# A change to a kernel

A Trainium2 kernel in raw Bass. Each change is traced through the code before it is run; then its result is given, and at the end why.

## The inputs

From the reference program:

~~~python
kernel_name = 'mk_perceiver_d1_seqx_r2_a2e981'
~~~

The reference program's inputs, by name, type and shape:

~~~text
x: float32 [2, 128, 2048]
ctx_4096: float32 [2, 2048, 2048]
L0_xattn_x1_scale: float32 [1]
L0_xattn_x1_zp: float32 [1]
L0_xattn_x2_scale: float32 [1]
L0_xattn_x2_zp: float32 [1]
L0_attn_attn_qkvw: float32 [2048, 6144]
L0_attn_attn_qkvb: float32 [6144]
L0_attn_attn_ow: float32 [2048, 2048]
L0_attn_attn_ob: float32 [2048]
L0_ffn_W_base: float32 [2048, 2048]
L0_ffn_b_base: float32 [2048]
L0_ffn_W_router: float32 [8, 2048]
L0_ffn_A: float32 [8, 16, 2048]
L0_ffn_B: float32 [8, 2048, 16]
~~~

## The kernel

This version passes the check below. Parts that the changes do not touch are left out, as marked.

~~~python
import concourse.bass as bass
from concourse import mybir
from contextlib import ExitStack
B, T, D = 2, 128, 2048
P = 128
HEADS, HD = 32, 64
EXPERTS, RANK = 8, 16
LORA_SCALING = 32.0 / RANK
EPS = 1e-5
KT = D // P
COLS = 512
CH = D // COLS
PIECES = 4
KP = KT // PIECES
PIECE = KP * COLS
GROUPS = HEADS * HD // COLS
TILES = COLS // P
AW = EXPERTS * RANK + EXPERTS
SCALE = HD ** -0.5
ROUND = 1.5 * 2.0 ** 23
QMAX = 255.0
BASE16 = 1024.0
CTX_PIECES = B * CH * PIECES
CTX_SLOTS = 2 * PIECES
HALF_FROM = CTX_PIECES - 2
OW0 = 3 * GROUPS
BASE0 = OW0 + CH
LORA = BASE0 + 1
def perceiver_layer(nc, x_in, ctx_pieces, quant_in, qkv_pieces, qk_bias_in, v_bias_in, ow_pieces, ob_in,
                    base_pieces, base_bias_in, aw_pieces, expert_b_in, out):
    fp32, f32r, fp16, u32 = mybir.dt.float32, mybir.dt.float32r, mybir.dt.float16, mybir.dt.uint32
    u8 = mybir.dt.uint8
    ALU = mybir.AluOpType
    ACT = mybir.ActivationFunctionType
    AX = mybir.AxisListType
    ctx = ExitStack()
    with ctx:
        def sb(name, shape, dt=fp32):
            return ctx.enter_context(nc.sbuf_tensor(name, shape, dt))
        def sem(name):
            return ctx.enter_context(nc.semaphore(name))
        x = sb("x", [P, B, D])
        xT = sb("xT", [P, KT, 2, B * T], f32r)
        xT_hi, xT_lo = xT[:, :, 0, :], xT[:, :, 1, :]
        attT_hi = sb("attT_hi", [P, KT, B * T], f32r)
        attT_lo = sb("attT_lo", [P, KT, B * T], f32r)
        raw = sb("raw", [P, PIECES, PIECE])
        hwT_hi, hwT_lo = (attT_lo[:, i, :] for i in range(2))
        expert_b_hi, expert_b_lo = (attT_hi[:, i * KT // 2:(i + 1) * KT // 2, :].rearrange("p k t -> p (k t)")
                                    for i in range(2))
        with nc.sbuf_tensor("ctx_raw", [P, CTX_SLOTS, PIECE], fp32) as ctx_raw:
            pass
        w_hi = sb("w_hi", [P, PIECES, PIECE], f32r)
        w_lo = sb("w_lo", [P, PIECES, PIECE], f32r)
        group = sb("group", [P, 3, 1024])
        qT = group[:, 0, :].rearrange("p (t n) -> p t n", t=TILES)
        kT = group[:, 1, :].rearrange("p (t n) -> p t n", t=TILES)
        v = group[:, 2, :].rearrange("p (b n) -> p b n", b=B)
        xn = group[:, 0:2, :].rearrange("p a n -> p (a n)")
        xq = group[:, 2, :].bitcast(fp16)
        xq_bytes = group[:, 0, 0:D // 4].bitcast(u8)
        soft = sb("soft", [P, 4, COLS])
        probs = soft[:, 0:2, :]
        probsT = soft[:, 2:4, :]
        xqT = soft[:, :, :].rearrange("p a n -> p (a n)").bitcast(fp16).rearrange(
            "p (b k t) -> p b k t", b=B, k=KT)
        h_part = soft[:, 0, :]
        h = soft[:, 1, :]
        rows = sb("rows", [P, 2, D])
        ctx_q = rows[:, :, :].rearrange("p a n -> p (a n)").bitcast(fp16).rearrange(
            "p (s n) -> p s n", s=PIECES)
        ctx_bytes = rows[:, :, :].rearrange("p a n -> p (a n)").bitcast(u8).rearrange(
            "p (s n two) -> p s n two", s=PIECES, two=2)
        expert_b = rows[:, 1, :]
        ident = sb("ident", [P, P])
        ident_h = sb("ident_h", [P, P], fp16)
        ones_h = sb("ones_h", [P, P], fp16)
        qk_bias = sb("qk_bias", [P, 2 * KT])
        quant = sb("quant", [P, 4])
        quant_col = sb("quant_col", [4, 1])
        quant_rows = sb("quant_rows", [4, P])
        inv_s1, inv_s2, centre, off1, off2, s12, col_scale, off12 = (sb(n, [P, 1]) for n in (
            "inv_s1", "inv_s2", "centre", "off1", "off2", "s12", "col_scale", "off12"))
        row_term = sb("row_term", [P, B])
        row_sum = sb("row_sum", [P, B])
        stats = sb("stats", [P, B, CH, 6])
        mean_var = sb("mean_var", [P, B, 2])
        var_eps, root, inv_root, better, rstd, xq_scale, xq_bias = (sb(n, [P, B]) for n in (
            "var_eps", "root", "inv_root", "better", "rstd", "xq_scale", "xq_bias"))
        row_max, neg_max, exp_sum, inv_sum = (sb(n, [P, 4, TILES]) for n in (
            "row_max", "neg_max", "exp_sum", "inv_sum"))
        expert_ids = sb("expert_ids", [P, EXPERTS])
        top_prob, route_exp, route_prob, one_hot, combine = (sb(n, [P, B, EXPERTS]) for n in (
            "top_prob", "route_exp", "route_prob", "one_hot", "combine"))
        top_id = sb("top_id", [P, B, EXPERTS], u32)
        top_idf = sb("top_idf", [P, B, EXPERTS])
        route_max, route_sum, route_inv, top2_sum, top2_inv = (sb(n, [P, B]) for n in (
            "route_max", "route_sum", "route_inv", "top2_sum", "top2_inv"))
        top2_weight = sb("top2_weight", [P, B, 2])
        ps = ctx.enter_context(nc.psum_tensor("ps", [P, 8, COLS], fp32))
        SET_A, SET_B = 0, 2
        SCORES, PROBST, ATT = 4, 6, 7
        x_in_done = [sem(f"x_in_done{b}") for b in range(B)]
        quant_in_done = sem("quant_in_done")
        quant_ones = sem("quant_ones")
        quant_spread = sem("quant_spread")
        quant_turned = sem("quant_turned")
        ident_ready = sem("ident_ready")
        qk_bias_done = sem("qk_bias_done")
        ctx_in = [sem(f"ctx_in{s}") for s in range(CTX_SLOTS)]
        ctx_half_in = [[sem(f"ctx_half_in{i}{h}") for h in range(2)] for i in range(2)]
        v0_in = [[sem(f"v0_in{j}{h}") for h in range(2)] for j in range(PIECES)]
        weights_in = [sem(f"weights_in{j}") for j in range(PIECES)]
        row_in = [sem(f"row_in{i}") for i in range(2)]
        constants = sem("constants")
        ident_zero = sem("ident_zero")
        setup = sem("setup")
        quant_ready = sem("quant_ready")
        root_arg, root_done = sem("root_arg"), sem("root_done")
        xq_affine = sem("xq_affine")
        xq_scaled = sem("xq_scaled")
        xq_ready = sem("xq_ready")
        xq_summed = sem("xq_summed")
        xq_turned = sem("xq_turned")
        xqT_ready = sem("xqT_ready")
        ctx_even = sem("ctx_even")
        ctx_odd = sem("ctx_odd")
        ctx_clear = sem("ctx_clear")
        ctx_used = sem("ctx_used")
        row_added = sem("row_added")
        x0_stats = sem("x0_stats")
        ctx_summed = sem("ctx_summed")
        sums_added = sem("sums_added")
        x1_ready = sem("x1_ready")
        x1_stats = sem("x1_stats")
        normalised = sem("normalised")
        xn_turned = sem("xn_turned")
        xT_hi_ready = sem("xT_hi_ready")
        xT_ready = sem("xT_ready")
        v0_half_ready = sem("v0_half_ready")
        w_hi_ready = sem("w_hi_ready")
        w_ready = sem("w_ready")
        w_used = sem("w_used")
        m0_done = sem("m0_done")
        qk_part = sem("qk_part")
        qk_stored = sem("qk_stored")
        k0_tile_done, k0_tile_part, k0_tile_stored = sem("k0_tile_done"), sem("k0_tile_part"), sem("k0_tile_stored")
        v_stored = sem("v_stored")
        scored = sem("scored")
        max_ready, neg_max_ready = sem("max_ready"), sem("neg_max_ready")
        exp_ready = sem("exp_ready")
        inv_sum_ready = sem("inv_sum_ready")
        probs_ready = sem("probs_ready")
        probs_turned = sem("probs_turned")
        probsT_ready = sem("probsT_ready")
        att_done = sem("att_done")
        att_hi_ready = sem("att_hi_ready")
        att_ready = sem("att_ready")
        bias_added = sem("bias_added")
        x2_ready = sem("x2_ready")
        x2_stats = sem("x2_stats")
        h_part_ready = sem("h_part_ready")
        h_ready = sem("h_ready")
        route_exps = sem("route_exps")
        route_arg = sem("route_arg")
        hw_ready = sem("hw_ready")
        hw_turned = sem("hw_turned")
        hwT_ready = sem("hwT_ready")
        expert_b_hi_ready = sem("expert_b_hi_ready")
        expert_b_ready = sem("expert_b_ready")
        out_summed = sem("out_summed")
        out_ready = sem("out_ready")
        stored = sem("stored")
        block = ctx.enter_context(nc.Block())
        def ctx_slot(c, j):
            return c % 2 * PIECES + j
        def ctx_bank(n):
            return SET_A if n % 2 else SET_B
        def half_of(half, width=PIECE):
            return slice(half * width // 2, (half + 1) * width // 2)
        def columns(n):
            return bass.ds(n * COLS, COLS)
        @block.sync
        def _(sp):
            sp.dma_start(x[:, 0, :], x_in[0, :, :]).then_inc(x_in_done[0], 16)
            def ctx_piece(c, slot):
                sp.dma_start(ctx_raw[:, slot, :], ctx_pieces[c, slot % PIECES, :, :]).then_inc(ctx_in[slot], 16)
            for slot in range(PIECES):
                ctx_piece(0, slot)
            sp.dma_start(x[:, 1, :], x_in[1, :, :]).then_inc(x_in_done[1], 16)
            for slot in range(PIECES, CTX_SLOTS):
                ctx_piece(1, slot)
            def slot_free(pair, slot):
                sp.wait_ge(ctx_odd if slot % 2 else ctx_even, (pair - 1) * PIECES + slot // 2 + 1)
            last_pair = B * CH // 2 - 1
            with sp.Fori(1, last_pair) as pair:
                for slot in range(CTX_SLOTS):
                    slot_free(pair, slot)
                    ctx_piece(2 * pair + slot // PIECES, slot)
            for slot in range(CTX_SLOTS):
                slot_free(last_pair, slot)
                if slot < CTX_SLOTS - 2:
                    ctx_piece(2 * last_pair + slot // PIECES, slot)
                else:
                    for half in range(2):
                        sp.dma_start(ctx_raw[:, slot, half_of(half)],
                                     ctx_pieces[B * CH - 1, slot % PIECES, :, half_of(half)])\
                          .then_inc(ctx_half_in[slot - CTX_SLOTS + 2][half], 16)
            def straight_piece(source, c, j):
                width = source.shape[-1] // 2
                for h in range(2):
                    part = slice(h * width, (h + 1) * width)
                    sp.dma_start(raw[:, j, part], source[c, j, :, part]).then_inc(weights_in[j], 16)
            def weight_piece(source, c, w, j):
                sp.wait_ge(w_ready, (w - 1) * PIECES + j + 1)
                straight_piece(source, c, j)
            for j in range(PIECES):
                for half in range(2):
                    sp.dma_start(raw[:, j, half_of(half)], qkv_pieces[0, j, :, half_of(half)]).then_inc(v0_in[j][half], 16)
            def halves_piece(c, w, i):
                pair, half = i // 2, i % 2
                sp.wait_ge(w_ready, (w - 1) * PIECES + i + 1)
                for h in range(2):
                    source = qkv_pieces[c, 2 * half + h, :, :].rearrange("p (k n) -> p k n", k=KP)
                    sp.dma_start(raw[:, i, h * PIECE // 2:(h + 1) * PIECE // 2].rearrange("p (k n) -> p k n", k=KP),
                                 source[:, :, pair * COLS // 2:(pair + 1) * COLS // 2]).then_inc(weights_in[i], 16)
            for i in range(PIECES):
                halves_piece(1, 1, i)
            sp.dma_start(qk_bias[:, :], qk_bias_in).then_inc(qk_bias_done, 16)
            for i in range(PIECES):
                halves_piece(2, 2, i)
            with sp.Fori(1, GROUPS) as g:
                for c in range(2):
                    for i in range(PIECES):
                        halves_piece(3 * g + c, 3 * g + c, i)
                for j in range(PIECES):
                    weight_piece(qkv_pieces, 3 * g + 2, 3 * g + 2, j)
            with sp.Fori(0, CH) as c:
                for j in range(PIECES):
                    weight_piece(ow_pieces, c, c + OW0, j)
            for j in range(PIECES):
                weight_piece(base_pieces, 0, BASE0, j)
            for j in range(PIECES):
                weight_piece(aw_pieces, 0, LORA, j)
            with sp.Fori(1, CH) as c:
                for j in range(PIECES):
                    weight_piece(base_pieces, c, c + LORA, j)
            for c in range(CH):
                for b in range(B):
                    sp.wait_ge(out_ready, 2 * c + b + 1)
                    sp.dma_start(out[b, :, c * COLS:(c + 1) * COLS], x[:, b, c * COLS:(c + 1) * COLS])\
                      .then_inc(stored, 16)
            sp.wait_ge(stored, 16 * CH * B)
        @block.gpsimd
        def _(pool):
            def make_ident(m, done):
                pool.affine_select(out=m[:, :], in_=m[:, :], compare_op=ALU.not_equal, fill=1.0, base=0,
                                   pattern=[[-1, P]], channel_multiplier=1).then_inc(done, 1)
            pool.memset(ident[:, :], 0.0).then_inc(ident_zero, 1)
            pool.memset(ident_h[:, :], 0.0).then_inc(ident_zero, 1)
            pool.wait_ge(ident_zero, 2)
            make_ident(ident, ident_ready)
            pool.memset(rows[:, :, :].rearrange("p a n -> p (a n)").bitcast(fp16), BASE16).then_inc(ctx_clear, 1)
            make_ident(ident_h, constants)
            pool.memset(ones_h[:, :], 1.0).then_inc(constants, 1)
            for e in range(EXPERTS):
                ins = pool.memset(expert_ids[:, e:e + 1], float(e))
            ins.then_inc(constants, 1)
            pool.wait_ge(ctx_used, CTX_PIECES)
            pool.wait_ge(w_hi_ready, PIECES)
            pool.dma_start(rows[:, 0, :], v_bias_in.partition_broadcast(P)).then_inc(row_in[0], 16)
            pool.wait_ge(w_used, PIECES)
            pool.dma_start(rows[:, 1, :], ob_in.partition_broadcast(P)).then_inc(row_in[1], 16)
            pool.wait_ge(row_in[1], 16)
            pool.wait_ge(normalised, B)
            pool.wait_ge(w_used, PIECES * (1 + 1))
            for b in range(B):
                pool.tensor_tensor(x[:, b, :], x[:, b, :], rows[:, 1, :], ALU.add).then_inc(bias_added, 1)
            pool.wait_ge(bias_added, B)
            pool.dma_start(expert_b, expert_b_in).then_inc(row_in[1], 16)
            pool.wait_ge(v_stored, B * GROUPS)
            pool.dma_start(rows[:, 0, :], base_bias_in.partition_broadcast(P)).then_inc(row_in[0], 16)
            pool.wait_ge(row_in[0], 32)
            pool.wait_ge(normalised, 2 * B)
            pool.wait_ge(hw_ready, B)
            for n in range(CH):
                for b in range(B):
                    xc = x[:, b, columns(n)]
                    pool.tensor_tensor(xc, xc, rows[:, 0, columns(n)], ALU.add).then_inc(bias_added, 1)
        @block.scalar
        def _(act):
            def ln_root(k, b):
                act.wait_ge(root_arg, k)
                act.activation(root[:, b:b + 1], var_eps[:, b:b + 1], ACT.Sqrt).then_inc(root_done, 1)
            def xq_scale_shift(b):
                act.wait_ge(xq_affine, b + 1)
                if b:
                    act.wait_ge(xq_ready, b)
                    act.wait_ge(xq_summed, b)
                act.activation(xq_bytes, x[:, b, :], ACT.Identity, scale=xq_scale[:, b:b + 1],
                               bias=xq_bias[:, b:b + 1]).then_inc(xq_scaled, 1)
            def xq_sums(b):
                act.wait_ge(xq_ready, b + 1)
                act.activation(xn, xq, ACT.Copy, accum_out=row_sum[:, b:b + 1]).then_inc(xq_summed, 1)
            def xq_copies(b):
                for i in range(2):
                    act.wait_ge(xq_turned, 2 * b + i + 1)
                    act.activation(xqT[:, b, 8 * i:8 * i + 8, :].rearrange("p k t -> p (k t)"),
                                   ps[:, 4 + 2 * b + i, :].bitcast(fp16), ACT.Copy).then_inc(xqT_ready, 1)
            def ctx_quantise(p):
                c, j = p // PIECES, p % PIECES
                act.wait_ge(ctx_in[ctx_slot(c, j)], 16 * (c // 2 + 1))
                if c:
                    act.wait_ge(ctx_used, p - PIECES + 1)
                else:
                    act.wait_ge(ctx_clear, 1)
                act.activation(ctx_bytes[:, j, :, 0], ctx_raw[:, ctx_slot(c, j), :], ACT.Identity,
                               scale=inv_s2[:, 0:1], bias=quant[:, 3:4]).then_inc(ctx_even, 1)
            def add_row_term(b):
                act.wait_ge(quant_ready, b + 2)
                act.activation(x[:, b, :], x[:, b, :], ACT.Identity, bias=row_term[:, b:b + 1]).then_inc(row_added, 1)
            def xT_round(k, b, tiles=range(4)):
                for i in tiles:
                    act.wait_ge(xn_turned, k + i + 1)
                    act.activation(xT_hi[:, 4 * i:4 * i + 4, b * T:(b + 1) * T],
                                   ps[:, 4 + i, :].rearrange("p (k t) -> p k t", k=4), ACT.Copy)\
                       .then_inc(xT_hi_ready, 1)
            act.dma_start(quant_col[:, :], quant_in.rearrange("(p o) -> p o", o=1)).then_inc(quant_in_done, 16)
            act.wait_ge(quant_ones, 1)
            act.wait_ge(quant_in_done, 16)
            act.activation(quant_rows[:, :], quant_rows[:, :], ACT.Copy, scale=quant_col[:, 0:1])\
               .then_inc(quant_spread, 1)
            act.wait_ge(quant_ready, 1)
            ln_root(1, 0)
            ctx_quantise(0)
            xq_scale_shift(0)
            ctx_quantise(2)
            xq_copies(0)
            xq_sums(0)
            ctx_quantise(4)
            ln_root(2, 1)
            ctx_quantise(6)
            add_row_term(0)
            xq_scale_shift(1)
            ctx_quantise(8)
            ctx_quantise(10)
            xq_sums(1)
            ctx_quantise(12)
            ctx_quantise(14)
            xq_copies(1)
            add_row_term(1)
            ctx_quantise(16)
            ctx_quantise(18)
            ln_root(3, 0)
            ctx_quantise(20)
            ctx_quantise(22)
            ctx_quantise(24)
            xT_round(0, 0)
            ctx_quantise(26)
            ctx_quantise(28)
            act.wait_ge(ctx_used, HALF_FROM - PIECES + 1)
            for half in range(2):
                act.wait_ge(ctx_half_in[0][half], 16)
                act.activation(ctx_bytes[:, 2, half_of(half), 0], ctx_raw[:, CTX_SLOTS - 2, half_of(half)], ACT.Identity,
                               scale=inv_s2[:, 0:1], bias=quant[:, 3:4]).then_inc(ctx_even, 1)
            def split_v0(j):
                act.wait_ge(v0_in[j][0], 16)
                act.activation(w_hi[:, j, half_of(0)], raw[:, j, half_of(0)], ACT.Copy).then_inc(v0_half_ready, 1)
                act.wait_ge(v0_in[j][1], 16)
                act.activation(w_hi[:, j, half_of(1)], raw[:, j, half_of(1)], ACT.Copy).then_inc(w_hi_ready, 1)
            def split(w, j, used=None, width=PIECE):
                act.wait_ge(weights_in[j], 32 * w)
                if used is not None:
                    act.wait_ge(w_used, used)
                if width == PIECE:
                    dst, src = w_hi[:, j, :], raw[:, j, :]
                else:
                    dst = w_hi[:, j, 0:2 * width].rearrange("p (k c) -> p k c", k=KP)[:, :, 0:AW]
                    src = raw[:, j, 0:width].rearrange("p (k c) -> p k c", k=KP)
                act.activation(dst, src, ACT.Copy).then_inc(w_hi_ready, 1)
            def split_next(w, j):
                split(w + 1, j, PIECES * w + j + 1)
            def store_part(which, g, w, pair, guard=None):
                act.wait_ge(w_used, PIECES * w + 2 * pair + 2)
                if guard is not None:
                    act.wait_ge(*guard)
                dst, bank = (kT if which else qT), (SET_B if pair else SET_A)
                for i in range(2):
                    t = 2 * pair + i
                    ins = act.activation(dst[:, t, :], ps[:, bank + i, 0:COLS // 2], ACT.Identity,
                                         bias=qk_bias[:, bass.ds(which * KT + g * TILES + t, 1)])
                ins.then_inc(qk_part, 1)
            def exps(g, q):
                act.wait_ge(neg_max_ready, 4 * g + q + 1)
                if q >= 2:
                    act.wait_ge(probs_turned, 4 * g + q - 1)
                for t in range(TILES):
                    ins = act.activation(probs[:, q % 2, t * T:(t + 1) * T],
                                         ps[:, SCORES + q % 2, t * T:(t + 1) * T], ACT.Exp, scale=SCALE,
                                         bias=neg_max[:, q, t:t + 1], accum_out=exp_sum[:, q, t:t + 1])
                ins.then_inc(exp_ready, 1)
            def copy_probsT(g, q):
                act.wait_ge(probs_turned, 4 * g + q + 1)
                if q >= 2:
                    act.wait_ge(att_done, 2 * g + 1)
                act.activation(probsT[:, q % 2, :], ps[:, PROBST, :], ACT.Copy).then_inc(probsT_ready, 1)
            def att_round(g, b):
                act.wait_ge(att_done, 2 * g + b + 1)
                act.activation(attT_hi[:, bass.ds(g * TILES, TILES), b * T:(b + 1) * T],
                               ps[:, ATT, :].rearrange("p (t n) -> p t n", t=TILES), ACT.Copy)\
                   .then_inc(att_hi_ready, 1)
            act.wait_ge(ctx_odd, CTX_PIECES // 2 - 2)
            split_v0(0)
            split_v0(1)
            ln_root(4, 1)
            split_v0(2)
            split_v0(3)
            xT_round(4, 1)
            for j in range(PIECES):
                split_next(0, j)
            act.wait_ge(qk_bias_done, 16)
            for which in range(2):
                w = 1 + which
                split_next(w, 0)
                split_next(w, 1)
                store_part(which, 0, w, 0, None if which else (xn_turned, 8))
                split_next(w, 2)
                if not which:
                    store_part(which, 0, w, 1)
                    split_next(w, 3)
            for t, (done, count), part in ((2, (k0_tile_done, 1), k0_tile_part), (3, (w_used, 3 * PIECES), qk_part)):
                act.wait_ge(done, count)
                act.activation(kT[:, t, :], ps[:, SET_B + t - 2, 0:COLS // 2], ACT.Identity,
                               bias=qk_bias[:, KT + t:KT + t + 1]).then_inc(part, 1)
            split_next(2, 3)
            def attention_1(g, w, store=False):
                exps(g, 0)
                exps(g, 1)
                split_next(w, 0)
                copy_probsT(g, 0)
# ... lines 441 to 448 left out
                copy_probsT(g, 2)
            with act.Fori(1, GROUPS) as g:
                wq = 3 * g
                attention_1(g - 1, wq, store=True)
# ... lines 453 to 483 left out
            for j in range(PIECES):
                split_next(LORA, j)
            act.wait_ge(w_used, PIECES * (LORA + 1))
            for b in range(B):
                act.activation(h_part[:, b * AW:(b + 1) * AW], ps[:, 4 + b, AW:2 * AW], ACT.Copy)\
# ... lines 489 to 498 left out
        def _(dve):
            steps = [0]
            def step(ins):
                steps[0] += 1
                ins.then_inc(setup, 1)
                dve.wait_ge(setup, steps[0])
            def ln_start(k, b):
                step(dve.bn_aggr(mean_var[:, b, :], stats[:, b, :, :].rearrange("p c s -> p (c s)")))
                dve.tensor_scalar(var_eps[:, b:b + 1], mean_var[:, b, 1:2], EPS, None, ALU.add)\
                   .then_inc(root_arg, 1)
            def ln_finish(k, b):
                dve.wait_ge(root_done, k)
                s = slice(b, b + 1)
                step(dve.reciprocal(inv_root[:, s], root[:, s]))
                step(dve.tensor_scalar(better[:, s], var_eps[:, s], inv_root[:, s], root[:, s], ALU.mult, ALU.add))
                step(dve.tensor_scalar(better[:, s], better[:, s], 0.5, None, ALU.mult))
                step(dve.reciprocal(rstd[:, s], better[:, s]))
            def normalise(b):
                dve.tensor_scalar(xn, x[:, b, :], mean_var[:, b, 0:1], rstd[:, b:b + 1], ALU.subtract, ALU.mult)\
                   .then_inc(normalised, 1)
            def quant_terms():
                dve.wait_ge(quant_turned, 1)
                step(dve.tensor_copy(quant[:, :], ps[:, SET_A, 0:4]))
                dve.reciprocal(inv_s1[:, :], quant[:, 0:1])
                dve.reciprocal(inv_s2[:, :], quant[:, 2:3])
                step(dve.tensor_scalar(centre[:, :], quant[:, 1:2], ROUND, ROUND, ALU.add, ALU.subtract))
                step(dve.tensor_scalar(centre[:, :], centre[:, :], 0.0, QMAX, ALU.max, ALU.min))
                dve.tensor_tensor(off1[:, :], centre[:, :], quant[:, 1:2], ALU.subtract)
                step(dve.tensor_tensor(s12[:, :], quant[:, 0:1], quant[:, 2:3], ALU.mult))
                step(dve.tensor_scalar(off2[:, :], quant[:, 3:4], -1.0, -BASE16, ALU.mult, ALU.add))
                dve.tensor_tensor(off12[:, :], s12[:, :], off2[:, :], ALU.mult)
                dve.tensor_tensor(col_scale[:, :], s12[:, :], off1[:, :], ALU.mult).then_inc(quant_ready, 1)
            def ln1_stats(b, n):
                dve.bn_stats(stats[:, b, n, :], x[:, b, n * COLS:(n + 1) * COLS]).then_inc(x0_stats, 1)
            def ln1_start(b):
                dve.wait_ge(x0_stats, CH * (b + 1))
                ln_start(b + 1, b)
            def ln1_affine(b):
                ln_finish(b + 1, b)
                s = slice(b, b + 1)
                step(dve.tensor_scalar(xq_scale[:, s], rstd[:, s], inv_s1[:, 0:1], None, ALU.mult))
                step(dve.tensor_scalar(xq_bias[:, s], xq_scale[:, s], mean_var[:, b, 0:1], -1.0, ALU.mult, ALU.mult))
                dve.tensor_scalar(xq_bias[:, s], xq_bias[:, s], quant[:, 1:2], None, ALU.add).then_inc(xq_affine, 1)
            def ln1_quantise(b):
                dve.wait_ge(xq_scaled, b + 1)
                if b:
                    dve.wait_ge(xq_turned, 2)
                dve.tensor_scalar(xq, xq_bytes, centre[:, 0:1], None, ALU.subtract).then_inc(xq_ready, 1)
            def ctx_quantise(p):
                c, j = p // PIECES, p % PIECES
                dve.wait_ge(ctx_in[ctx_slot(c, j)], 16 * (c // 2 + 1))
                if c:
                    dve.wait_ge(ctx_used, p - PIECES + 1)
                else:
                    dve.wait_ge(ctx_clear, 1)
                dve.tensor_scalar(ctx_bytes[:, j, :, 0], ctx_raw[:, ctx_slot(c, j), :], inv_s2[:, 0:1],
                                  quant[:, 3:4], ALU.mult, ALU.add).then_inc(ctx_odd, 1)
            def x1_update(b, n):
                c = b * CH + n
                xc = x[:, b, columns(n)]
                dve.wait_ge(ctx_summed, c + 1)
# ... lines 560 to 570 left out
            def row_terms(b):
                dve.wait_ge(xq_summed, b + 1)
                step(dve.tensor_scalar(row_term[:, b:b + 1], off1[:, :], float(D), row_sum[:, b:b + 1],
                                       ALU.mult, ALU.add))
                dve.tensor_scalar(row_term[:, b:b + 1], row_term[:, b:b + 1], off12[:, 0:1], None,
                                  ALU.mult).then_inc(quant_ready, 1)
            def xT_rest(k, b, tiles=range(4)):
                for i in tiles:
                    dve.wait_ge(xT_hi_ready, k + i + 1)
                    part = xT_hi[:, 4 * i:4 * i + 4, b * T:(b + 1) * T].bitcast(fp32)
                    dve.tensor_tensor(xT_lo[:, 4 * i:4 * i + 4, b * T:(b + 1) * T],
                                      ps[:, 4 + i, :].rearrange("p (k t) -> p k t", k=4), part,
                                      ALU.subtract).then_inc(xT_ready, 1)
            dve.memset(quant_rows[:, :], 1.0).then_inc(quant_ones, 1)
            quant_terms()
            dve.wait_ge(x_in_done[0], 16)
            for n in range(CH):
                ln1_stats(0, n)
            ln1_start(0)
# ... lines 590 to 593 left out
            dve.wait_ge(x_in_done[1], 16)
            for n in range(CH):
                ln1_stats(1, n)
            ln1_start(1)
# ... lines 598 to 611 left out
            x1_update(0, 3)
            dve.wait_ge(x1_stats, CH)
            ln_start(3, 0)
            ctx_quantise(19)
# ... lines 616 to 625 left out
            x1_update(1, 2)
            dve.wait_ge(ctx_used, CTX_PIECES - PIECES)
            for half in range(2):
                dve.wait_ge(ctx_half_in[1][half], 16)
                dve.tensor_scalar(ctx_bytes[:, 3, half_of(half), 0], ctx_raw[:, CTX_SLOTS - 1, half_of(half)],
                                  inv_s2[:, 0:1], quant[:, 3:4], ALU.mult, ALU.add).then_inc(ctx_odd, 1)
            def split(w, j, width=PIECE):
                dve.wait_ge(w_hi_ready, PIECES * w + j + 1)
                if width == PIECE:
                    dst, src, hi = w_lo[:, j, :], raw[:, j, :], w_hi[:, j, :].bitcast(fp32)
                else:
                    both = w_hi[:, j, 0:2 * width].rearrange("p (k c) -> p k c", k=KP)
                    dst, hi = both[:, :, AW:2 * AW], both[:, :, 0:AW].bitcast(fp32)
                    src = raw[:, j, 0:width].rearrange("p (k c) -> p k c", k=KP)
                dve.tensor_tensor(dst, src, hi, ALU.subtract).then_inc(w_ready, 1)
            x1_update(1, CH - 1)
            dve.wait_ge(x1_stats, 2 * CH)
            ln_start(4, 1)
            split(0, 0)
# ... lines 645 to 651 left out
            def store_v(g, w, bank):
                dve.wait_ge(w_used, PIECES * (w + 1))
                for b in range(B):
                    dve.tensor_tensor(v[:, b, :], ps[:, bank + b, :], rows[:, 0, columns(g)], ALU.add)\
                       .then_inc(v_stored, 1)
            def store_pair(which, g, pair):
                count = 4 * g + 2 * which + pair + 1
                dve.wait_ge(qk_part, count)
                part = (kT if which else qT)[:, 2 * pair:2 * pair + 2, :]
                bank = SET_B if pair else SET_A
                dve.tensor_tensor(part, part, ps[:, bank:bank + 2, COLS // 2:COLS], ALU.add).then_inc(qk_stored, 1)
            dve.wait_ge(row_in[0], 16)
# ... lines 664 to 681 left out
            def maxima(g, q):
                dve.wait_ge(scored, 4 * g + q + 1)
                dve.tensor_reduce(row_max[:, q, :], ps[:, SCORES + q % 2, :].rearrange("p (t n) -> p t n", t=TILES),
                                  AX.X, ALU.max).then_inc(max_ready, 1)
                dve.wait_ge(max_ready, 4 * g + q + 1)
                dve.tensor_scalar(neg_max[:, q, :], row_max[:, q, :], -SCALE, None, ALU.mult)\
                   .then_inc(neg_max_ready, 1)
            def divide_by_sums(g, q):
                dve.wait_ge(exp_ready, 4 * g + q + 1)
                dve.reciprocal(inv_sum[:, q, :], exp_sum[:, q, :]).then_inc(inv_sum_ready, 1)
                dve.wait_ge(inv_sum_ready, 4 * g + q + 1)
                for t in range(TILES):
                    part = probs[:, q % 2, t * T:(t + 1) * T]
                    ins = dve.tensor_scalar(part, part, inv_sum[:, q, t:t + 1], None, ALU.mult)
                ins.then_inc(probs_ready, 1)
            def att_rest(g, b):
                dve.wait_ge(att_hi_ready, 2 * g + b + 1)
                dve.tensor_tensor(attT_lo[:, bass.ds(g * TILES, TILES), b * T:(b + 1) * T],
                                  ps[:, ATT, :].rearrange("p (t n) -> p t n", t=TILES),
                                  attT_hi[:, bass.ds(g * TILES, TILES), b * T:(b + 1) * T].bitcast(fp32),
                                  ALU.subtract).then_inc(att_ready, 1)
            def attention_1(g, w, store=False):
# ... lines 704 to 717 left out
                att_rest(g, 0)
            with dve.Fori(1, GROUPS) as g:
                wq = 3 * g
                attention_1(g - 1, wq, store=True)
# ... lines 722 to 734 left out
            def x2_update(w, c, b, bank, used=None):
                dve.wait_ge(w_used, PIECES * (w + 1) if used is None else used)
                xc = x[:, b, c * COLS:(c + 1) * COLS]
                dve.tensor_tensor(xc, xc, ps[:, bank, :], ALU.add).then_inc(x2_ready, 1)
                updates[0] += 1
                dve.wait_ge(x2_ready, updates[0])
                dve.bn_stats(stats[:, b, c, :], xc).then_inc(x2_stats, 1)
# ... lines 742 to 758 left out
            x2_update(OW0 + 3, 3, 0, SET_A, used=PIECES * (OW0 + 3))
            dve.wait_ge(x2_stats, 2 * CH - 1)
            ln_start(5, 0)
            ln_finish(5, 0)
# ... lines 763 to 766 left out
            x2_update(OW0 + 3, 3, 1, SET_A + 1)
            dve.wait_ge(x2_stats, 2 * CH)
            ln_start(6, 1)
            split(BASE0, 2)
# ... lines 771 to 820 left out
            def out_update(c, bank):
                for b in range(B):
                    dve.wait_ge(bias_added, B + B * c + b + 1)
                    dve.wait_ge(out_summed, B * c + b + 1)
                    xc = x[:, b, c * COLS:(c + 1) * COLS]
                    dve.tensor_tensor(xc, xc, ps[:, bank + b, :], ALU.add).then_inc(out_ready, 1)
# ... lines 827 to 834 left out
        def _(pe):
            def ctx_sums(b, n, bank, j, steps, done=False):
                for k in steps:
                    kt = j * KP + k
                    ins = pe.matmul(ps[:, bank + 1, :], ones_h[:, :], ctx_q[:, j, k * COLS:(k + 1) * COLS],
                                    start=kt == 0, stop=kt == KT - 1)
                if done:
                    ins.then_inc(ctx_summed, 1)
            def ctx_products(b, n, bank, j, steps):
                for k in steps:
                    kt = j * KP + k
                    ins = pe.matmul(ps[:, bank, :], xqT[:, b, kt, :], ctx_q[:, j, k * COLS:(k + 1) * COLS],
                                    start=kt == 0, stop=kt == KT - 1)
                return ins
            def ctx_chunk(b, n, bank0):
                c = b * CH + n
                for j in range(PIECES):
                    quantised = ctx_odd if j % 2 else ctx_even
                    if c * PIECES + j < HALF_FROM:
                        pe.wait_ge(quantised, 2 * c + j // 2 + 1)
                        parts = (range(KP),)
                    else:
                        parts = (range(KP // 2), range(KP // 2, KP))
                    for half, steps in enumerate(parts):
                        if len(parts) > 1:
                            pe.wait_ge(quantised, 2 * c + 2 + half)
                        ctx_sums(b, n, bank0, j, steps, done=steps[-1] == KP - 1 and j == PIECES - 1)
                        ins = ctx_products(b, n, bank0, j, steps)
                    ins.then_inc(ctx_used, 1)
            def turn_xn(k, b):
                pe.wait_ge(normalised, k // 4 + 1)
                for i in range(4):
                    if k:
                        pe.wait_ge(xT_ready, k - 4 + i + 1)
                    elif i >= 2:
                        pe.wait_ge(xqT_ready, 4)
                    for t in range(4):
                        kt = 4 * i + t
                        ins = pe.transpose(ps[:, 4 + i, t * P:(t + 1) * P], xn[:, kt * P:(kt + 1) * P], ident[:, :])
                    ins.then_inc(xn_turned, 1)
            def turn_xq(b):
                pe.wait_ge(xq_ready, b + 1)
                for i in range(2):
                    for t in range(8):
                        kt = 8 * i + t
                        ins = pe.transpose(ps[:, 4 + 2 * b + i, :].bitcast(fp16)[:, t * P:(t + 1) * P],
                                           xq[:, kt * P:(kt + 1) * P], ident_h[:, :])
                    ins.then_inc(xq_turned, 1)
# ... lines 883 to 888 left out
            for b in range(B):
                for n in range(CH):
                    c = b * CH + n
                    if c >= 2:
                        pe.wait_ge(x1_ready, c - 1)
                    ctx_chunk(b, n, ctx_bank(n))
                    if c == 2:
                        turn_xq(1)
                    elif c == CH - 1:
                        pe.wait_ge(xqT_ready, 4)
                    elif c == CH + 1:
                        turn_xn(0, 0)
            HIGH, LOW, ALL = (0, 2), (1,), (0, 1, 2)
            def tokens_piece(lhs_hi, lhs_lo, j, first_bank, batches, closes=True, products=ALL, steps=range(KP)):
                for b in batches:
                    tok = slice(b * T, (b + 1) * T)
                    for k in steps:
                        kt = j * KP + k
                        cols = slice(k * COLS, (k + 1) * COLS)
                        for n in products:
                            a, w = ((lhs_hi, w_hi), (lhs_hi, w_lo), (lhs_lo, w_hi))[n]
                            ins = pe.matmul(ps[:, first_bank + b, :], a[:, kt, tok], w[:, j, cols],
                                            start=kt == 0 and n == 0,
                                            stop=closes and kt == KT - 1 and n == products[-1])
                return ins
            def piece_ready(w, j):
                pe.wait_ge(w_ready, PIECES * w + j + 1)
            def tokens_chunk(lhs_hi, lhs_lo, w, bank):
                for j in range(PIECES):
                    piece_ready(w, j)
                    tokens_piece(lhs_hi, lhs_lo, j, bank, range(B)).then_inc(w_used, 1)
            def features_high(i, t):
                pair, half = i // 2, i % 2
                for k in range(KT // 2):
                    kt = half * KT // 2 + k
                    cols = slice((2 * k + t) * P, (2 * k + t + 1) * P)
                    pe.matmul(ps[:, (SET_B if pair else SET_A) + t, :], w_hi[:, i, cols],
                              xT[:, kt, :, :].rearrange("p a n -> p (a n)"),
                              start=kt == 0, stop=False, skip_group_check=True)
            def features_low(i, t):
                pair, half = i // 2, i % 2
                for k in range(KT // 2):
                    kt = half * KT // 2 + k
                    cols = slice((2 * k + t) * P, (2 * k + t + 1) * P)
                    ins = pe.matmul(ps[:, (SET_B if pair else SET_A) + t, 0:B * T], w_lo[:, i, cols],
                                    xT_hi[:, kt, :], start=False, stop=kt == KT - 1, skip_group_check=True)
                return ins
            def features_piece(w, i):
                pe.wait_ge(w_hi_ready, PIECES * w + i + 1)
                features_high(i, 0)
                features_high(i, 1)
                piece_ready(w, i)
                features_low(i, 0)
                features_low(i, 1).then_inc(w_used, 1)
            def features_first(w, g):
                pe.wait_ge(w_hi_ready, PIECES * w + 1)
                for t in range(B):
                    pe.wait_ge(v_stored, B * (g - 1) + t + 1)
                    features_high(0, t)
                piece_ready(w, 0)
                features_low(0, 0)
                features_low(0, 1).then_inc(w_used, 1)
            pe.wait_ge(x1_ready, 2 * CH - 1)
            pe.wait_ge(xT_ready, 4)
            for j in range(PIECES):
# ... lines 954 to 959 left out
            for j in range(PIECES):
                piece_ready(0, j)
                tokens_piece(xT_hi, xT_lo, j, SET_B, (0,), products=LOW)
                if not j:
                    pe.wait_ge(xT_ready, 8)
                tokens_piece(xT_hi, xT_lo, j, SET_B, (1,)).then_inc(w_used, 1)
            pe.wait_ge(x1_ready, 2 * CH)
            features_piece(1, 0)
            features_piece(1, 1)
# ... lines 969 to 980 left out
            features_high(3, 1)
            features_low(3, 1).then_inc(w_used, 1)
            def scores(g, b, tiles=range(TILES)):
                if b:
                    pe.wait_ge(exp_ready, 4 * g + 2)
                tok = slice(b * T, (b + 1) * T)
                for t in tiles:
                    for odd in range(2):
                        r = slice(HD * odd, HD * (odd + 1))
                        ins = pe.matmul(ps[:, SCORES + odd, t * T:(t + 1) * T], qT[r, t, tok], kT[r, t, tok],
                                        start=True, stop=True)
                        if t == TILES - 1:
                            ins.then_inc(scored, 1)
            def turn_probs(g, q):
                pe.wait_ge(probs_ready, 4 * g + q + 1)
                if q:
                    pe.wait_ge(probsT_ready, 4 * g + q)
                for t in range(TILES):
                    ins = pe.transpose(ps[:, PROBST, t * T:(t + 1) * T], probs[:, q % 2, t * T:(t + 1) * T],
                                       ident[:, :])
                ins.then_inc(probs_turned, 1)
            def attend(g, b):
                pe.wait_ge(probsT_ready, 4 * g + 2 * b + 2)
                pe.wait_ge(v_stored, B * (g + 1))
                if b:
                    pe.wait_ge(att_ready, 2 * g + b)
                for t in range(TILES):
                    for odd in range(2):
                        head = 2 * t + odd
                        ins = pe.matmul(ps[HD * odd:HD * (odd + 1), ATT, t * T:(t + 1) * T],
                                        v[:, b, head * HD:(head + 1) * HD], probsT[:, odd, t * T:(t + 1) * T],
                                        start=True, stop=True)
                ins.then_inc(att_done, 1)
# ... lines 1014 to 1018 left out
            scores(0, 0, range(3, TILES))
            with pe.Fori(1, GROUPS) as g:
                wq = 3 * g
                last = g - 1
# ... lines 1023 to 1043 left out
            def ow_piece(w, j, bank, batches=range(B)):
                piece_ready(w, j)
                return tokens_piece(attT_hi, attT_lo, j, bank, batches)
            last = GROUPS - 1
            pe.wait_ge(att_ready, 2 * last)
            ow_piece(OW0, 0, SET_B).then_inc(w_used, 1)
            turn_probs(last, 0)
            ow_piece(OW0, 1, SET_B).then_inc(w_used, 1)
            turn_probs(last, 1)
            scores(last, 1)
            ow_piece(OW0, 2, SET_B).then_inc(w_used, 1)
            attend(last, 0)
            turn_probs(last, 2)
            ow_piece(OW0 + 1, 0, SET_A).then_inc(w_used, 1)
            turn_probs(last, 3)
            pe.wait_ge(att_ready, 2 * last + 1)
            ow_piece(OW0, 3, SET_B, (0,))
            attend(last, 1)
            ow_piece(OW0 + 1, 1, SET_A).then_inc(w_used, 1)
            pe.wait_ge(att_ready, 2 * last + 2)
            ow_piece(OW0, 3, SET_B, (1,)).then_inc(w_used, 1)
            ow_piece(OW0 + 1, 2, SET_A).then_inc(w_used, 1)
            ow_piece(OW0 + 1, 3, SET_A).then_inc(w_used, 1)
            pe.wait_ge(x2_ready, 2)
            tokens_chunk(attT_hi, attT_lo, OW0 + 2, SET_B)
# ... lines 1069 to 1072 left out
            for j in range(PIECES):
                tokens_piece(attT_hi, attT_lo, j, SET_A, (1,)).then_inc(w_used, 1)
                if j == 2:
                    turn_xn(8, 0)
# ... lines 1077 to 1084 left out
            for j in range(PIECES):
                tokens_piece(xT_hi, xT_lo, j, SET_B, (1,), closes=False).then_inc(w_used, 1)
            for j in range(PIECES):
                piece_ready(LORA, j)
                for b in range(B):
                    for k in range(KP):
                        kt = j * KP + k
                        for n, (a, width) in enumerate(((xT_hi, 2 * AW), (xT_lo, AW))):
                            ins = pe.matmul(ps[:, 4 + b, 0:width], a[:, kt, b * T:(b + 1) * T],
                                            w_hi[:, j, k * 2 * AW:k * 2 * AW + width],
                                            start=kt == 0 and n == 0, stop=kt == KT - 1 and n == 1)
                ins.then_inc(w_used, 1)
            def base_chunk(c, bank, pieces=range(PIECES)):
                for j in pieces:
                    piece_ready(LORA + c, j)
                    tokens_piece(xT_hi, xT_lo, j, bank, range(B), closes=False).then_inc(w_used, 1)
            def add_lora(c, bank, batches=range(B)):
                for b in batches:
                    tok = slice(b * T, (b + 1) * T)
                    for n, (a, w) in enumerate(((hwT_hi, expert_b_hi), (hwT_hi, expert_b_lo), (hwT_lo, expert_b_hi))):
                        ins = pe.matmul(ps[:, bank + b, :], a[:, tok], w[:, c * COLS:(c + 1) * COLS],
                                        start=False, stop=n == 2)
                    ins.then_inc(out_summed, 1)
# ... lines 1108 to 1127 left out
def _in_pieces(w, chunks):
    n = w.shape[1] // chunks
    return w.reshape(PIECES, KP, P, chunks, n).transpose(3, 0, 2, 1, 4).reshape(chunks, PIECES, P, KP * n)
def kernel(x, ctx_4096, L0_xattn_x1_scale, L0_xattn_x1_zp, L0_xattn_x2_scale, L0_xattn_x2_zp, L0_attn_attn_qkvw,
           L0_attn_attn_qkvb, L0_attn_attn_ow, L0_attn_attn_ob, L0_ffn_W_base, L0_ffn_b_base, L0_ffn_W_router,
           L0_ffn_A, L0_ffn_B):
    import numpy as np
    import concourse.bacc as bacc
    from concourse.bass_utils import run_bass_kernel_spmd
    x, ctx_4096, qkvw, qkvb, ow, ob, w_base, b_base, w_router, a, b = (np.asarray(t) for t in (
# ... lines 1138 to 1141 left out
    arrays = {
        "x_in": x,
        "ctx_pieces": np.concatenate([_in_pieces(c, CH) for c in ctx_4096]),
        "quant_in": np.concatenate([np.asarray(t).reshape(1) for t in (
            L0_xattn_x1_scale, L0_xattn_x1_zp, L0_xattn_x2_scale, L0_xattn_x2_zp)]),
        "qkv_pieces": chunks[order],
        "qk_bias_in": qkvb[:2 * D].reshape(2 * KT, P).T,
        "v_bias_in": qkvb[2 * D:],
        "ow_pieces": _in_pieces(ow, CH),
        "ob_in": ob,
        "base_pieces": _in_pieces(w_base.T, CH),
        "base_bias_in": b_base,
        "aw_pieces": _in_pieces(np.concatenate([a.reshape(EXPERTS * RANK, D), w_router]).T, 1),
# ... lines 1155 to 1158 left out
    args = [nc.dram_tensor(n, t.shape, mybir.dt.from_np(t.dtype), kind="ExternalInput").ap()
            for n, t in arrays.items()]
    out = nc.dram_tensor("out", (B, T, D), mybir.dt.float32, kind="ExternalOutput").ap()
# ... lines 1162 to 1165 left out
~~~

## The check

Each version is built for the chip and then run in the instruction-level simulator with its race detector on. The run must end, and the outputs must be finite and agree with the reference within bounds. A version can fail by a data race, a semaphore race, a deadlock, NaN or inf, wrong values, a read of memory that it has not written, or a refusal by the build. The simulator fills memory that was never written with NaN and refuses most reads of bytes that still belong to an earlier tile.

## Change 1, to the kernel above

~~~diff
--- before.py
+++ after.py
@@ -44,13 +44,14 @@
         xT_hi, xT_lo = xT[:, :, 0, :], xT[:, :, 1, :]
         attT_hi = sb("attT_hi", [P, KT, B * T], f32r)
         attT_lo = sb("attT_lo", [P, KT, B * T], f32r)
-        raw = sb("raw", [P, PIECES, PIECE])
         hwT_hi, hwT_lo = (attT_lo[:, i, :] for i in range(2))
         expert_b_hi, expert_b_lo = (attT_hi[:, i * KT // 2:(i + 1) * KT // 2, :].rearrange("p k t -> p (k t)")
                                     for i in range(2))
         with nc.sbuf_tensor("ctx_raw", [P, CTX_SLOTS, PIECE], fp32) as ctx_raw:
             pass
         w_hi = sb("w_hi", [P, PIECES, PIECE], f32r)
+        with nc.sbuf_tensor("raw", [P, PIECES, PIECE], fp32) as raw:
+            pass
         w_lo = sb("w_lo", [P, PIECES, PIECE], f32r)
         group = sb("group", [P, 3, 1024])
         qT = group[:, 0, :].rearrange("p (t n) -> p t n", t=TILES)
@@ -212,14 +213,15 @@
                     part = slice(h * width, (h + 1) * width)
                     sp.dma_start(raw[:, j, part], source[c, j, :, part]).then_inc(weights_in[j], 16)
             def weight_piece(source, c, w, j):
-                sp.wait_ge(w_ready, (w - 1) * PIECES + j + 1)
+                sp.wait_ge(w_used, (w - 1) * PIECES + j + 1)
                 straight_piece(source, c, j)
             for j in range(PIECES):
+                sp.wait_ge(ctx_odd if j % 2 else ctx_even, CTX_PIECES // 2 - 1 if j < 2 else CTX_PIECES // 2 + 1)
                 for half in range(2):
                     sp.dma_start(raw[:, j, half_of(half)], qkv_pieces[0, j, :, half_of(half)]).then_inc(v0_in[j][half], 16)
             def halves_piece(c, w, i):
                 pair, half = i // 2, i % 2
-                sp.wait_ge(w_ready, (w - 1) * PIECES + i + 1)
+                sp.wait_ge(w_used, (w - 1) * PIECES + i + 1)
                 for h in range(2):
                     source = qkv_pieces[c, 2 * half + h, :, :].rearrange("p (k n) -> p k n", k=KP)
                     sp.dma_start(raw[:, i, h * PIECE // 2:(h + 1) * PIECE // 2].rearrange("p (k n) -> p k n", k=KP),
@@ -235,8 +237,10 @@
                         halves_piece(3 * g + c, 3 * g + c, i)
                 for j in range(PIECES):
                     weight_piece(qkv_pieces, 3 * g + 2, 3 * g + 2, j)
-            with sp.Fori(0, CH) as c:
+            for c in range(CH):
                 for j in range(PIECES):
+                    if c == 1 and j == PIECES - 1:
+                        sp.wait_ge(w_used, PIECES * OW0 + 6)
                     weight_piece(ow_pieces, c, c + OW0, j)
             for j in range(PIECES):
                 weight_piece(base_pieces, 0, BASE0, j)
~~~

### Trace

1. The diff, hunk by hunk.
 - Allocation: `raw` loses its own 32 KiB per partition. It is opened and closed after `w_hi`, so `w_lo` follows at the same address.
 - `weight_piece` and `halves_piece`: the SP wait moves from `w_ready` to `w_used`, same value.
 - First `raw` loads: new waits on `ctx_even`/`ctx_odd`.
 - Output-weight loads: `sp.Fori(0, CH)` becomes a Python loop, with an extra `w_used` wait at c=1, j=3.

2. Addresses. PIECE is 4·512 = 2048 fp32, 8 KiB. `ctx_raw` has 8 slots, 64 KiB. It closes, then `w_hi` takes bytes 0–32K of that region, and `raw` and then `w_lo` take 32K–64K. So `raw[j]`, `w_lo[j]` and ctx slot 4+j share bytes. Space shrinks by 32 KiB.

3. Is the in-place split legal? DVE runs `dve.tensor_tensor(dst, src, hi, ALU.subtract)` with dst `w_lo[:, j, :]` and src `raw[:, j, :]`, now identical bytes. The Trainium skill warns about partially overlapping operands in two-port modes; here the overlap is exact, element on element, and it gives `tensor_tensor` no two-port mode. ACT's earlier read of `raw[j]` precedes it through `w_hi_ready` at 4w+j+1. For the narrow router/LoRA pieces dst lies in `w_hi`, so only a read touches `raw`. The write destroys `raw[j]`, but `split` is its last printed reader.

4. First loads against context slots. Slots 4–7 last hold pieces 28, 29, 30, 31. Even pieces 0..28 give 15 increments of `ctx_even`, and piece 30 adds two halves, 17. Odd pieces give 15, then 17 after piece 31. The waits are `CTX_PIECES // 2 - 1` = 15 for j=0,1 and 16+1 = 17 for j=2,3. Each count means the last reader of exactly that slot finished, and increments come from one engine each.

5. Could those waits block for ever? ACT quantises 28 and both halves of 30 before `split_v0(0)`; DVE quantises 31 before `split(0, 0)`. Neither printed path needs `v0_in` first, and SP has already issued every context DMA. No cycle there.

6. Reload after use, first trips. `halves_piece(1, 1, i)` waits `w_used` ≥ i+1. For chunk 0 the PE runs the LOW products over j and increments after batch 1 of piece j, the last reader of `w_lo[j]`; matmuls complete in program order per the Trainium skill. For chunk 1 `features_low(i, 1).then_inc(w_used, 1)` ends each piece, value 4+i+1. Matches.

7. Does the later reload starve ACT? `split_next(w, j)` already waits `w_used` ≥ 4w+j+1 before writing `w_hi[j]`. The load of w+1, j now waits for the same number, so the printed splits gain latency rather than a new dependency. The `qk_bias` DMA sits behind loads 1,0..3, needing `w_used` 4; ACT waits for it after `split_next(0, 3)`, which needs 4 too.

8. Middle trips. For g=2, c=0, w=6, i=3 the wait is 5·4+4 = 24, the last v piece of chunk 5. The PE loop body and `attention_1` are partly left out; what is printed there uses the same numbering for `w_hi`.

9. Do the output chunks break the order? With OW0 = 12 the base is 48. PE increments: 49 OW0 j0, 50 j1, 51 j2, 52 OW0+1 j0, 53 OW0+1 j1, 54 OW0 j3, 55 and 56 OW0+1 j2, j3. Loads of OW0+1 j0..2 wait 49, 50, 51: right. j3 would wait 52, too early, but the added `PIECES * OW0 + 6` is 54, exactly OW0 j3. OW0+2 waits 53..56, after uses at 52, 53, 55, 56.

10. Does 54 deadlock in SP's queue? Increments up to 54 need OW0 j0..3 and OW0+1 j0, j1, all loaded before that wait. The statically unrolled loop reads the same `source[c, j]`.

11. Last trips. OW0+3 and BASE0 increment in j order during batch 1, after batch 0. LORA increments after both batches; its wait through `piece_ready` covers DVE's read of `raw`. `base_chunk` increments piece by piece. Each reload follows ACT, DVE and PE on that slot. `weights_in[j]` still gains 32 per chunk, its previous wait satisfied before the next load.

12. Weighing. No printed line yields a fault. The riskiest access is the OW0+1 j3 reload over `w_lo[3]`, closed by `sp.wait_ge(w_used, PIECES * OW0 + 6)`. Remaining risk lies in unseen PE ordering inside the group loop. The forecast is a pass.

Verdict before the run: it passes the check (chance of passing: 88 in 100).

### Result

The version passed the check.

## Why change 1 passed

A near version failed with a data race:

~~~text
RaceCondition: Single-core race (core 0)
WRITE(raw) without proper synchronization with prior op READ(w_lo) which is PE instruction #2011, but this WRITE is only synchronized with PE instructions through #2005. The current op is SDMA packets on HWDGE queue of SP (qSPDynamicHW) engines 0,1,2,3,4,5,6,7,8,9,10,11,12,13,14,15 (#147 on engine 0).
Prior Instruction I-3306 :  PE Matmult out=[dt.float32@ps_set+1024:[[4096, 128], [1, 512]]] in=[dt.float32r@w_lo_set+6144:[[8192, 128], [1, 512]], dt.float32r@attT_hi_set+3072:[[4096, 128], [1, 128]]] start_tensor_calc=False stop_tensor_calc=False tile_size=(128, 128) tile_position=(0, 0) 
[cut]
~~~

From that version to this one:

~~~diff
--- before.py
+++ after.py
@@ -238,6 +238,8 @@
                 for j in range(PIECES):
                     weight_piece(qkv_pieces, 3 * g + 2, 3 * g + 2, j)
-            with sp.Fori(0, CH) as c:
+            for c in range(CH):
                 for j in range(PIECES):
+                    if c == 1 and j == PIECES - 1:
+                        sp.wait_ge(w_used, PIECES * OW0 + 6)
                     weight_piece(ow_pieces, c, c + OW0, j)
             for j in range(PIECES):
~~~

`raw[j]` and `w_lo[j]` are now the same bytes, so a reload must wait for the PE's last read of that slot. `w_used` counts pieces, and on the printed lines its order matches the slots except in the output chunks. From 48 the PE increments for OW0 j0, j1, j2 (49–51), OW0+1 j0 (52), OW0+1 j1 (53), OW0 j3 (54). The ordinary wait for OW0+1 j3 is (13−1)·4+3+1 = 52, met before OW0 j3 has been read. `sp.wait_ge(w_used, PIECES * OW0 + 6)` raises it to 54, after `ow_piece(OW0, 3, SET_B, (1,))`.

The near version lacks that line. Its message names an SP DMA WRITE(raw) against a PE READ(w_lo) at 6144 = 3·2048 (slot 3), with `attT_hi` at 3072 = 12·256 (kt 12) and output at 1024 (`SET_B`, batch 0): the first low product of `ow_piece(OW0, 3, SET_B, (0,))`. Synchronisation reached #2005; four transposes of `turn_probs(last, 3)`, one high product, then the low one give #2011, consistent with a wait for 52.

The rule comes from the code and the message: a semaphore count frees a slot only if that slot's last reader precedes the increment. The race was not run on a chip.

The trace in hindsight. The forecast was right. Step 9 decided it: recounting gives 52 for the ordinary wait and 54 for OW0 j3, and the near version's message bears this out. Step 10's check that increments up to 54 need nothing queued behind that wait also holds on the printed PE lines. Step 8 (group loop) and step 11 (batch 0 of OW0+3 and BASE0) rested partly on left-out lines. The pass settles, for the simulator, the doubts over those lines and over the in-place subtract of step 3.

To carry over. When a load buffer is made to share bytes with an operand and its reload wait moves to a piece counter, list the increments in the consumer's issue order and check each slot's last reader against its count, above all where two chunks interleave.
